# A change to a kernel

A Trainium2 kernel in Tile for eight cores. Each change is traced through the code before it is run; then its result is given, and at the end why.

## The inputs

From the reference program:

~~~python
kernel_name = 'mk_adj_resnorm_d2_adj_64_15752b'
def setup_float32(seed: int = 0):
    np.random.seed(seed)
    _w = jnp.asarray
    def _rec_inputs():
        import jax
        import jax.numpy as jnp
        _gk = jax.random.key(0)
        x = -0.0005207 + 1.001 * jax.random.normal(jax.random.fold_in(_gk, 1), (16, 1024, 64), jnp.float32)
        _w = (1.0 + jnp.arange(1024, dtype=jnp.float32)) ** -0.5
        _w = _w / _w.mean()
        _pij = jnp.clip(0.015625 * _w[:, None] * _w[None, :], 0.0, 1.0)
        _a = jax.random.uniform(jax.random.fold_in(_gk, 2), (1024, 1024)) < _pij
        _a = jnp.logical_or(_a, jnp.swapaxes(_a, -1, -2))
        _a = jnp.logical_or(_a, jnp.eye(1024, dtype=bool))
        _af = _a.astype(jnp.float32)
        _af = _af * jax.random.uniform(jax.random.fold_in(_gk, 3), (1024, 1024), jnp.float32, 0.05, 1)
        adj = _af
        return x, adj
    x, adj = _rec_inputs()
    def _L0_gnn_setup():
        import jax, jax.numpy as jnp
        import numpy as np
        B, N, C_IN, C_OUT = (16, 2048, 64, 64)
        key = jax.random.key(0)
        ks = jax.random.split(key, 7)
        scale = 1.0 / np.sqrt(C_IN)
        return {'x': jax.random.normal(ks[0], (B, N, C_IN), dtype=jnp.float32), 'adj': jax.random.uniform(ks[1], (N, N), dtype=jnp.float32), 'Wq': jax.random.normal(ks[2], (C_OUT, C_IN), dtype=jnp.float32) * scale, 'bq': jax.random.normal(ks[3], (C_OUT,), dtype=jnp.float32) * scale, 'Wk': jax.random.normal(ks[4], (C_OUT, C_IN), dtype=jnp.float32) * scale, 'bk': jax.random.normal(ks[5], (C_OUT,), dtype=jnp.float32) * scale, 'Wv': jax.random.normal(ks[6], (C_OUT, C_IN), dtype=jnp.float32) * scale}
    _L0_gnn_all = _L0_gnn_setup()
    _L0_gnn_in = {k: v for k, v in _L0_gnn_all.items() if k in ('Wq', 'bq', 'Wk', 'bk', 'Wv', )}
    del _L0_gnn_all
    def _L1_gnn_setup():
        import jax, jax.numpy as jnp
        import numpy as np
        B, N, IN_SIZE, K, OUT = (32, 2048, 64, 2, 64)
        NUM_MATRICES = 2 * K + 1
        key = jax.random.key(0)
        k1, k2, k3, k4 = jax.random.split(key, 4)
        inputs_and_state = jax.random.normal(k1, (B, N, IN_SIZE), dtype=jnp.float32)
        support0 = jax.random.uniform(k2, (N, N), dtype=jnp.float32) / N
        support1 = jax.random.uniform(k3, (N, N), dtype=jnp.float32) / N
        fan_in, fan_out = (IN_SIZE * NUM_MATRICES, OUT)
        std = 1.414 * np.sqrt(2.0 / (fan_in + fan_out))
        weight = jax.random.normal(k4, (fan_in, fan_out), dtype=jnp.float32) * std
        bias = jnp.zeros((OUT,), dtype=jnp.float32)
        return {'inputs_and_state': inputs_and_state, 'support0': support0, 'support1': support1, 'weight': weight, 'bias': bias}
    _L1_gnn_all = _L1_gnn_setup()
    _L1_gnn_in = {k: v for k, v in _L1_gnn_all.items() if k in ('weight', 'bias', )}
    del _L1_gnn_all
    return {
        "x": x,
        "adj": adj,
        "L0_gnn_Wq": _L0_gnn_in["Wq"],
        "L0_gnn_bq": _L0_gnn_in["bq"],
        "L0_gnn_Wk": _L0_gnn_in["Wk"],
        "L0_gnn_bk": _L0_gnn_in["bk"],
        "L0_gnn_Wv": _L0_gnn_in["Wv"],
        "L1_gnn_weight": _L1_gnn_in["weight"],
        "L1_gnn_bias": _L1_gnn_in["bias"],
    }
def setup_inputs():
    return {k: jnp.asarray(v).astype(jnp.bfloat16) for k, v in setup_float32(0).items()}
~~~

## The kernel

This version passes the check below.

~~~python
from concourse import mybir
import concourse.bass as bass
from concourse.masks import make_identity
F32 = mybir.dt.float32
BF = mybir.dt.bfloat16
ACT = mybir.ActivationFunctionType
ALU = mybir.AluOpType
AX = mybir.AxisListType
def input_shard_spec():
    return {"x": (("core_a", "core_b", "hbm"), None, None)}
def kernel(tc, ins, outs):
    nc = tc.nc
    E = mybir.EngineType
    with (
        tc.tile_pool(name="const", bufs=1) as cp,
        tc.tile_pool(name="data", bufs=1) as dp,
        tc.tile_pool(name="small", bufs=2) as sp,
        tc.tile_pool(name="psM", bufs=1, space=bass.MemoryType.PSUM) as psM,
    ):
        adjT = [dp.tile([128, 8, 4, 128], BF, name=f"adjT{half}") for half in range(2)]
        every = [dp.tile([128, 8, 512], BF, name=f"every{b}") for b in range(2)]
        with (
            tc.collective(replica_groups=[list(range(8))], shared_outs=[adjT[0][:], adjT[1][:], every[0][:], every[1][:]], sems=4) as cc,
            tc.manual_schedule(engines={E.PE, E.DVE, E.Activation, E.Pool}),
        ):
            body(tc, ins, outs, cc, cp, dp, sp, psM, adjT, every)
def body(tc, ins, outs, cc, cp, dp, sp, psM, adjT, every):
    nc = tc.nc
    x, adj = ins["x"], ins["adj"]
    wq, wk, bk, wv = (ins["L0_gnn_" + k] for k in ("Wq", "Wk", "bk", "Wv"))
    w1, b1 = ins["L1_gnn_weight"], ins["L1_gnn_bias"]
    out = outs[0]
    ident = cp.tile([128, 128], BF, name="ident")
    make_identity(nc, ident[:])
    x_sb = dp.tile([128, 2, 8, 64], BF, name="x_sb")
    wqk = cp.tile([64, 3, 64], BF, name="wqk")
    bk_sb = cp.tile([64, 1], BF, name="bk_sb")
    w1_sb = cp.tile([128, 5, 64], BF, name="w1_sb")
    bias_bc = cp.tile([128, 64], BF, name="bias_bc")
    adj_sb = dp.tile([128, 1024], BF, name="adj_sb")
    xv = x.rearrange("b (p t) c -> p b t c", t=8)
    nc.sync.dma_start(out=x_sb[:, 0], in_=xv[:, 0])
    nc.scalar.dma_start(out=wqk[:, 0, :], in_=wq[:, :])
    nc.scalar.dma_start(out=wqk[:, 1, :], in_=wk[:, :])
    nc.scalar.dma_start(out=bk_sb[:, 0:1], in_=bk[:].rearrange("(p f) -> p f", f=1))
    pid = nc.sync.partition_id()
    nc.sync.dma_start(out=adj_sb[:], in_=adj.rearrange("(p t) m -> p t m", t=8)[:, bass.ds(pid, 1), :].rearrange("p t m -> p (t m)"))
    nc.sync.dma_start(out=x_sb[:, 1], in_=xv[:, 1])
    nc.sync.dma_start(out=wqk[:, 2, :], in_=wv[:, :])
    nc.scalar.preload_act_table_set("natural_log_exp_and_others")
    w1v = w1.rearrange("(k c) o -> c k o", c=64)
    nc.gpsimd.dma_start(out=w1_sb[0:64], in_=w1v)
    nc.gpsimd.dma_start(out=w1_sb[64:128], in_=w1v)
    nc.gpsimd.dma_start(out=bias_bc[:], in_=b1[:].rearrange("(f c) -> f c", f=1).broadcast_to([128, 64]))
    cen = cp.tile([128, 128], BF, name="cen")
    nc.vector.memset(cen[:], 0.0)
    nc.vector.memset(cen[0:64, 0:64], -1.0 / 64)
    nc.vector.memset(cen[64:128, 64:128], -1.0 / 64)
    ones2 = cp.tile([128, 128], BF, name="ones2")
    nc.vector.memset(ones2[:], 0.0)
    nc.vector.memset(ones2[0:64, 0:64], 1.0 / 64)
    nc.vector.memset(ones2[64:128, 64:128], 1.0 / 64)
    onesblk = cp.tile([128, 2], BF, name="onesblk")
    nc.vector.memset(onesblk[:], 0.0)
    nc.vector.memset(onesblk[0:64, 0:1], 1.0 / 64)
    nc.vector.memset(onesblk[64:128, 1:2], 1.0 / 64)
    eps = cp.tile([128, 1], F32, name="eps")
    nc.vector.memset(eps[:], 1e-5)
    wvblk = cp.tile([128, 128], BF, name="wvblk")
    nc.vector.memset(wvblk[:], 0.0)
    w3blk = cp.tile([128, 3, 128], BF, name="w3blk")
    nc.vector.memset(w3blk[:], 0.0)
    nc.vector.tensor_add(cen[:], cen[:], ident[:])
    at = cp.tile([128, 128], BF, name="at")
    dvec = cp.tile([128, 1], F32, name="dvec")
    xt = [dp.tile([128, 512], BF, name=f"xt{b}") for b in range(2)]
    gt = [dp.tile([128, 1024], BF, name=f"gt{b}") for b in range(2)]
    v_sb = dp.tile([128, 8, 2, 64], BF, name="v_sb")
    negm = cp.tile([128, 16], F32, name="negm")
    ssum = cp.tile([128, 16], F32, name="ssum")
    rsum = cp.tile([128, 16], F32, name="rsum")
    Ex = dp.tile([128, 16, 1024], BF, name="Ex")
    us = dp.tile([128, 16, 64], BF, name="us")
    u_sb = dp.tile([128, 2, 8, 64], F32, name="u_sb")
    slot = dp.tile([128, 2, 512], BF, name="slot")
    P = {}
    def bank(tag, dtype=F32, shape=(128, 512)):
        return psM.tile(list(shape), dtype, name=tag)
    def transpose_x(b, pst):
        P["xt"] = pst
        for i in range(4):
            nc.tensor.transpose(pst[:, i, :], x_sb[:, b, 2 * i : 2 * i + 2, :].rearrange("p h c -> p (h c)"), ident[:])
    def xt_out(b):
        nc.vector.tensor_copy(xt[b][:], P["xt"][:].rearrange("a t p -> a (t p)"))
    def g_mm(b, h, psg):
        P["g", h] = psg
        nc.tensor.matmul(psg[:], lhsT=at[64 * h : 64 * h + 64, :], rhs=xt[b][64 * h : 64 * h + 64, :], start=True, stop=True)
    def g_out_act(b, h, lo, hi):
        nc.scalar.activation(gt[b][:, 512 * h + lo : 512 * h + hi], P["g", h][:, lo:hi], ACT.Identity, bias=dvec[:, 0:1])
    def g_out_dve(b, h, lo, hi):
        nc.vector.tensor_scalar(gt[b][:, 512 * h + lo : 512 * h + hi], P["g", h][:, lo:hi], dvec[:, 0:1], None, op0=ALU.add)
    def v_mm(b, tag):
        psv = P["v"] = bank(tag)
        for i in range(4):
            nc.tensor.matmul(psv[:, 128 * i : 128 * i + 128], lhsT=xt[b][:, 128 * i : 128 * i + 128], rhs=wvblk[:], start=True, stop=True, skip_group_check=True)
    def v_out(b):
        nc.scalar.copy(v_sb[:, :, b], P["v"][:].rearrange("p (t c) -> p t c", c=64))
    S = {}
    def s_mm(k):
        b, t = divmod(k, 8)
        S[k] = ps = psS.tile([128, 1024], F32, name="S")
        col = 512 * (t % 2) + 128 * (t // 2)
        for h in range(2):
            hs = slice(64 * h, 64 * h + 64)
            nc.tensor.matmul(ps[:, 512 * h : 512 * h + 512], lhsT=gt[b][hs, col : col + 128], rhs=xt[b][hs, :], start=True, stop=True)
    def s_max(k):
        nc.vector.tensor_reduce(negm[:, k : k + 1], S[k][:], axis=AX.X, op=ALU.max, negate=True)
    def s_exp(k):
        nc.scalar.activation(Ex[:, k, :], S[k][:], ACT.Exp, bias=negm[:, k : k + 1], accum_out=ssum[:, k : k + 1])
    with tc.tile_pool(name="ps0", bufs=1, space=bass.MemoryType.PSUM) as ps0:
        t0 = [ps0.tile([128, 4, 128], BF, name="b0"), *(ps0.tile([128, 512], F32, name=f"b{k}") for k in range(1, 6))]
        transpose_x(0, t0[0])
        xt_out(0)
        psw = t0[1]
        for h in range(2):
            hs = slice(64 * h, 64 * h + 64)
            nc.tensor.matmul(psw[hs, 0:128], lhsT=wqk[:, 1], rhs=wqk[:, 0].unsqueeze(1).broadcast_to([64, 2, 64]), start=True, stop=True, skip_group_check=True)
        nc.vector.tensor_copy(at[:], psw[:, 0:128])
        g_mm(0, 0, t0[4])
        g_mm(0, 1, t0[5])
        for h in range(2):
            hs = slice(64 * h, 64 * h + 64)
            nc.tensor.matmul(psw[hs, 192:193], lhsT=wqk[:, 0], rhs=bk_sb[:], start=True, stop=True, skip_group_check=True)
        nc.vector.tensor_copy(dvec[:], psw[:, 192:193])
        g_out_dve(0, 0, 0, 256)
        g_out_act(0, 1, 0, 256)
        g_out_dve(0, 0, 256, 512)
        def adj_block(half):
            pt = bank(("mm", "acc")[half], BF, (128, 4, 128))
            for t in range(4):
                nc.tensor.transpose(pt[:, t, :], adj_sb[:, 4 * half + t :: 8], ident[:])
            nc.scalar.copy(slot[:, half], pt[:].rearrange("m t n -> m (t n)"))
            if half == 0:
                g_out_act(0, 1, 256, 512)
            inc = cc.remote_dma_broadcast_einops(adjT[half][:].rearrange("m r t n -> m r (t n)"), slot[:, half], remote_sem=cc.sems[half], repeat="R p f -> S p R f")
            cc.wait_inc(cc.sems[half], inc, acquire=[adjT[half][:]])
        adj_block(0)
        for h in range(2):
            hs = slice(64 * h, 64 * h + 64)
            nc.tensor.matmul(psw[hs, 128:192], lhsT=wqk[:, 2], rhs=cen[0:64, 0:64], start=True, stop=True, skip_group_check=True)
        for h in range(2):
            hs = slice(64 * h, 64 * h + 64)
            nc.scalar.copy(wvblk[hs, hs], psw[hs, 128:192])
    psS_cm = tc.tile_pool(name="psS", bufs=3, space=bass.MemoryType.PSUM, reuse_waits="tile")
    psS = psS_cm.__enter__()
    s_mm(0)
    s_max(0)
    adj_block(1)
    s_mm(1)
    s_exp(0)
    v_mm(0, "mm")
    v_out(0)
    s_mm(2)
    w3 = cp.tile([128, 3, 64], F32, name="w3")
    w24 = cp.tile([128, 64], F32, name="w24")
    nc.gpsimd.tensor_add(w24[:], w1_sb[:, 2], w1_sb[:, 4])
    nc.gpsimd.tensor_add(w3[:, 0], w24[:], w24[:])
    nc.gpsimd.tensor_add(w3[:, 1], w1_sb[:, 1], w1_sb[:, 3])
    nc.gpsimd.tensor_sub(w3[:, 2], w1_sb[:, 0], w24[:])
    for h in range(2):
        hs = slice(64 * h, 64 * h + 64)
        nc.gpsimd.tensor_add(w3[hs, 2], w3[hs, 2], ident[hs, hs])
    w3m = cp.tile([128, 4], F32, name="w3m")
    bias_c = cp.tile([128, 64], BF, name="bias_c")
    def w3_means():
        nc.vector.tensor_reduce(w3m[:, 0:3], w3[:], axis=AX.X, op=ALU.add)
        nc.vector.tensor_reduce(w3m[:, 3:4], bias_bc[:], axis=AX.X, op=ALU.add)
        nc.vector.tensor_scalar_mul(w3m[:], w3m[:], 1.0 / 64)
        for k in range(3):
            for h in range(2):
                hs = slice(64 * h, 64 * h + 64)
                nc.gpsimd.tensor_scalar(w3blk[hs, k, hs], w3[hs, k], w3m[hs, k : k + 1], None, op0=ALU.subtract)
        nc.gpsimd.tensor_scalar(bias_c[:], bias_bc[:], w3m[:, 3:4], None, op0=ALU.subtract)
    ob = [dp.tile([128, 8, 64], BF, name=f"o{b}") for b in range(2)]
    biasb = bias_c[:].unsqueeze(1).broadcast_to([128, 8, 64])
    def w3_mm(dst, lhs, k, start):
        for i in range(4):
            nc.tensor.matmul(dst[:, 128 * i : 128 * i + 128], lhsT=lhs[:, 128 * i : 128 * i + 128], rhs=w3blk[:, k], start=start and i == 0, stop=False, skip_group_check=True)
    def a_blk(tn, tm):
        return adjT[tm // 4][:, tn, tm % 4, :]
    def u_mm(b, half, tag, part=None):
        if half == 0 and part != 1:
            P["u", b] = bank(tag)
        for tn in range(8) if part is None else range(4 * part, 4 * part + 4):
            for tm in range(4 * half, 4 * half + 4):
                nc.tensor.matmul(P["u", b][:, 64 * tn : 64 * tn + 64], lhsT=a_blk(tn, tm), rhs=v_sb[:, tm, b], start=tn == 0 and tm == 0, stop=tm == 7, skip_group_check=True)
    def u_out(b):
        nc.scalar.copy(u_sb[:, b].rearrange("p t c -> p (t c)"), P["u", b][:])
    def recip(lo, hi):
        nc.vector.reciprocal(rsum[:, lo:hi], ssum[:, lo:hi])
    def us_pool(k):
        nc.gpsimd.tensor_scalar(us[:, k], u_sb[:, k // 8, k % 8], rsum[:, k : k + 1], None, op0=ALU.mult)
    def hop(dst, rhs, tms, tns, start):
        for k, tn in enumerate(tns):
            for tm in tms:
                nc.tensor.matmul(dst[:, 64 * k : 64 * k + 64], lhsT=a_blk(tn, tm), rhs=rhs[:, tm], start=start and k == 0 and tm == 0, stop=tm == 7, skip_group_check=True)
    def ln2(b, pv, lo, hi):
        n = hi - lo
        sq2 = sp.tile([128, n, 64], F32, name=f"sq2_{n}")
        ss = sp.tile([128, n], F32, name=f"ss_{n}")
        l2 = sp.tile([128, n], F32, name=f"l2_{n}")
        rs2 = sp.tile([128, n], F32, name=f"rs2_{n}")
        pv = pv.rearrange("p (t c) -> p t c", c=64)
        nc.scalar.activation(sq2[:], pv, ACT.Square)
        yield
        nc.vector.tensor_reduce(ss[:], sq2[:], axis=AX.X, op=ALU.add)
        nc.scalar.activation(l2[:], ss[:], ACT.Ln, bias=eps[:, 0:1], scale=1.0 / 64)
        nc.scalar.activation(rs2[:], l2[:], ACT.Exp, scale=-0.5)
        yield
        nc.vector.tensor_tensor(ob[b][:, lo:hi], pv, rs2[:].unsqueeze(2).broadcast_to([128, n, 64]), op=ALU.mult)
        send(b, lo, hi)
        yield
    ov = out.rearrange("(r b) (p t) c -> b p r (t c)", b=2, t=8)
    def send(b, lo, hi):
        if hi < 8:
            return
        inc = cc.remote_dma_broadcast_einops(every[b][:], ob[b][:].rearrange("p t c -> p (t c)"), remote_sem=cc.sems[2 + b], repeat="R p f -> S p R f")
        cc.wait_inc(cc.sems[2 + b], inc, acquire=[every[b][:]])
    sq0 = dp.tile([128, 512], BF, name="sq0")
    lv0 = dp.tile([128, 512], F32, name="lv0")
    rs0 = dp.tile([128, 512], F32, name="rs0")
    xn0 = dp.tile([128, 512], BF, name="xn0")
    z20 = dp.tile([128, 8, 64], BF, name="z20")
    a0 = dp.tile([128, 8, 64], BF, name="a0")
    z20f = z20[:].rearrange("p t c -> p (t c)")
    a0f = a0[:].rearrange("p t c -> p (t c)")
    def av0(lo, hi):
        if lo == 0:
            P["acc0"] = bank("mm")
            nc.tensor.matmul(P["acc0"][:], lhsT=cen[:], rhs=xt[0][:], start=True, stop=False, skip_group_check=True)
        for k in range(lo, hi):
            for h in range(2):
                nc.tensor.matmul(P["acc0"][64 * h : 64 * h + 64, :], lhsT=us[:, k], rhs=Ex[:, k, 512 * h : 512 * h + 512], start=False, stop=k == 7, skip_group_check=True)
    def var0_mm():
        P["var0"] = bank("acc")
        nc.tensor.matmul(P["var0"][:], lhsT=ones2[:], rhs=sq0[:], start=True, stop=True)
    def rstd0_act():
        nc.scalar.activation(lv0[:], P["var0"][:], ACT.Ln, bias=eps[:, 0:1])
        nc.scalar.activation(rs0[:], lv0[:], ACT.Exp, scale=-0.5)
    def z20_mm():
        P["z20"] = bank("mm")
        w3_mm(P["z20"], xn0, 0, True)
    def a0_mm(part):
        if part == 0:
            P["a0"] = bank("acc")
            w3_mm(P["a0"], xn0, 1, True)
        hop(P["a0"][:, 256 * part : 256 * part + 256], z20, range(8), range(4 * part, 4 * part + 4), False)
    def y0_mm(part, tns=None):
        if part == 0:
            P["y0"] = bank("mm")
            nc.tensor.matmul(P["y0"][:], lhsT=ident[:], rhs=biasb, start=True, stop=False, skip_group_check=True)
            w3_mm(P["y0"], xn0, 2, False)
        for tn in tns or range(4):
            tn += 4 * part
            hop(P["y0"][:, 64 * tn : 64 * tn + 64], a0, range(8), [tn], False)
    def nop():
        pass
    def us_pools(lo, hi):
        for k in range(lo, hi):
            us_pool(k)
    fill = [
        (lambda: transpose_x(1, bank("acc", BF, (128, 4, 128))), nop, lambda: xt_out(1)),
        (lambda: (g_mm(1, 0, bank("mm")), v_mm(1, "acc")), lambda: v_out(1), lambda: g_out_dve(1, 0, 0, 512)),
        (lambda: u_mm(0, 0, "mm", 0), nop, nop),
        (lambda: (g_mm(1, 1, bank("acc")), u_mm(0, 0, "mm", 1)), lambda: g_out_act(1, 1, 0, 512), w3_means),
        (lambda: u_mm(1, 0, "acc"), nop, lambda: recip(0, 4)),
        (lambda: u_mm(0, 1, "mm"), lambda: u_out(0), nop),
        (lambda: u_mm(1, 1, "acc", 0), nop, lambda: (recip(4, 6), us_pools(0, 6))),
        (lambda: u_mm(1, 1, "acc", 1), lambda: u_out(1), lambda: (recip(6, 8), us_pools(6, 8))),
        (lambda: av0(0, 5), nop, nop),
        (lambda: av0(5, 8), lambda: nc.scalar.activation(sq0[:], P["acc0"][:], ACT.Square), nop),
        (var0_mm, rstd0_act, nop),
        (nop, nop, lambda: (nc.vector.tensor_tensor(xn0[:], P["acc0"][:], rs0[:], op=ALU.mult), recip(8, 10), us_pools(8, 10))),
        (z20_mm, nop, lambda: (nc.vector.tensor_copy(z20f, P["z20"][:]), recip(10, 11), us_pools(10, 11))),
        (lambda: a0_mm(0), nop, lambda: (recip(11, 12), us_pools(11, 12))),
        (lambda: a0_mm(1), lambda: nc.scalar.copy(a0f, P["a0"][:]), lambda: (recip(12, 14), us_pools(12, 14))),
        (lambda: y0_mm(0), nop, nop),
    ]
    for k in range(16):
        pe, act, dve = fill[k]
        pe()
        if k + 3 < 16:
            s_mm(k + 3)
        if k + 1 < 16:
            s_max(k + 1)
        dve()
        if k + 1 < 16:
            s_exp(k + 1)
        act()
    psS_cm.__exit__(None, None, None)
    with tc.tile_pool(name="psT", bufs=1, space=bass.MemoryType.PSUM, reuse_waits="tile") as psT:
        T = [psT.tile([128, 512], F32, name=f"t{k}") for k in range(6)]
        acc1 = [T[2], T[3]]
        psv, pz2, pz1, pz0 = T[4], T[5], T[0], T[1]
        def av1(k):
            for q in range(2):
                for h in range(2):
                    nc.tensor.matmul(acc1[q][64 * h : 64 * h + 64, 0:256], lhsT=us[:, k], rhs=Ex[:, k, 512 * h + 256 * q : 512 * h + 256 * q + 256], start=False, stop=k == 15, skip_group_check=True)
        for q in range(2):
            nc.tensor.matmul(acc1[q][:, 0:256], lhsT=cen[:], rhs=xt[1][:, 256 * q : 256 * q + 256], start=True, stop=False, skip_group_check=True)
        for k in range(8, 14):
            av1(k)
        for k in (14, 15):
            recip(k, k + 1)
            nc.vector.tensor_scalar(us[:, k], u_sb[:, 1, k - 8], rsum[:, k : k + 1], None, op0=ALU.mult)
            av1(k)
        y0_mm(1, range(0, 2))
        yc = dp.tile([128, 2, 256], BF, name="yc")
        sq = dp.tile([128, 2, 256], BF, name="sq")
        for q in range(2):
            nc.vector.tensor_copy(yc[:, 1 - q], acc1[1 - q][:, 0:256])
            nc.scalar.activation(sq[:, q], acc1[q][:, 0:256], ACT.Square)
        for i in range(4):
            nc.tensor.matmul(psv[:, 2 * i : 2 * i + 2], lhsT=sq[:, i // 2, 128 * (i % 2) : 128 * (i % 2) + 128], rhs=onesblk[:], start=True, stop=True, skip_group_check=True)
        ycf = yc[:].rearrange("p q n -> p (q n)")
        for k, pz in enumerate((pz2, pz1, pz0)):
            w3_mm(pz, ycf, k, True)
        y0_mm(1, range(2, 4))
        lnv = dp.tile([128, 8], F32, name="lnv")
        rstd = dp.tile([128, 8], F32, name="rstd")
        nc.scalar.activation(lnv[:], psv[:, 0:8], ACT.Ln, bias=eps[:, 0:1])
        nc.scalar.activation(rstd[:], lnv[:], ACT.Exp, scale=-0.5)
        l0 = ln2(0, P["y0"][:], 0, 8)
        next(l0)
        z2 = dp.tile([128, 8, 64], BF, name="z2")
        z1 = dp.tile([128, 8, 64], F32, name="z1")
        z0 = dp.tile([128, 8, 64], BF, name="z0")
        def z_out(dst, src, lo, hi):
            nc.vector.tensor_tensor(dst[:, lo:hi], src[:].rearrange("p (t c) -> p t c", c=64)[:, lo:hi], rstd[:, lo:hi].unsqueeze(2).broadcast_to([128, hi - lo, 64]), op=ALU.mult)
        z_out(z2, pz2, 0, 4)
        z_out(z2, pz2, 4, 8)
        pa = [T[2], T[3]]
        lo4, hi4 = range(4), range(4, 8)
        hop(pa[0], z2, lo4, lo4, True)
        hop(pa[1], z2, lo4, hi4, True)
        z_out(z1, pz1, 0, 8)
        hop(pa[0], z2, hi4, lo4, False)
        next(l0)
        a1 = dp.tile([128, 8, 64], BF, name="a1")
        def a1_out(g):
            nc.vector.tensor_tensor(a1[:, 4 * g : 4 * g + 4], pa[g][:, 0:256].rearrange("p (t c) -> p t c", c=64), z1[:, 4 * g : 4 * g + 4], op=ALU.add)
        a1_out(0)
        hop(pa[1], z2, hi4, hi4, False)
        a1_out(1)
        z_out(z0, pz0, 0, 8)
        next(l0)
        py = [T[4], T[5]]
        for g in range(2):
            nc.tensor.matmul(py[g][:, 0:256], lhsT=ident[:], rhs=bias_c[:].unsqueeze(1).broadcast_to([128, 4, 64]), start=True, stop=False, skip_group_check=True)
            hop(py[g], a1, lo4, (lo4, hi4)[g], False)
        l1 = [ln2(1, py[g][:, 0:256], 4 * g, 4 * g + 4) for g in range(2)]
        for g in range(2):
            nc.tensor.matmul(py[g][:, 0:256], lhsT=ident[:], rhs=z0[:, 4 * g : 4 * g + 4], start=False, stop=False, skip_group_check=True)
            hop(py[g], a1, hi4, (lo4, hi4)[g], False)
            next(l1[g])
        for _ in range(2):
            for g in range(2):
                next(l1[g])
    for b in range(2):
        nc.sync.dma_start(out=ov[b][:, 0:4], in_=every[b][:, 0:4])
        (nc.gpsimd if b == 0 else nc.scalar).dma_start(out=ov[b][:, 4:8], in_=every[b][:, 4:8])
~~~

## The check

Each version is built for the chip and then run in the instruction-level simulator with its race detector on. The run must end, and the outputs must be finite and agree with the reference within bounds. A version can fail by a data race, a semaphore race, a deadlock, NaN or inf, wrong values, a read of memory that it has not written, or a refusal by the build. The simulator fills memory that was never written with NaN and refuses most reads of bytes that still belong to an earlier tile. Tile gives a tile its slot at its first write; tiles of one tag take their slots in the order in which the code first writes them, while other ready work may be reordered; a deadlock over slots is found when the kernel is built. The race detector takes semaphore waits and drains, with what follows from them, as order. Queue order serves between TensorE's matmuls and transposes, except in the row-tile case below; on another engine it does not order a compute instruction's write after an earlier compute instruction's read, whatever the distance. It also counts as data races, when nothing orders them, two engines on one PSUM bank and 32-partition quadrant, reads included; two matmuls from different row tiles of one tiling mode into one bank and quadrant; and two Pool instructions in which different Q7 cores both read or both write the same 16 partitions, the cores being counted from each operand's start partition. A wait on an engine's compute instruction covers its earlier compute instructions. Most reads of SBUF or PSUM bytes last written under another tensor's name are refused, padding included.

## Change 1, to the kernel above

~~~diff
--- before.py
+++ after.py
@@ -1,5 +1,6 @@
 from concourse import mybir
 import concourse.bass as bass
+from concourse.libnrt import CoreAddress, get_dma_mask_from_physical, logical_to_physical_core_id
 from concourse.masks import make_identity
 F32 = mybir.dt.float32
 BF = mybir.dt.bfloat16
@@ -18,9 +19,9 @@
         tc.tile_pool(name="psM", bufs=1, space=bass.MemoryType.PSUM) as psM,
     ):
         adjT = [dp.tile([128, 8, 4, 128], BF, name=f"adjT{half}") for half in range(2)]
-        every = [dp.tile([128, 8, 512], BF, name=f"every{b}") for b in range(2)]
+        every = [dp.tile([128, 7, n], BF, name=f"every{k}") for k, n in enumerate((512, 256, 256))]
         with (
-            tc.collective(replica_groups=[list(range(8))], shared_outs=[adjT[0][:], adjT[1][:], every[0][:], every[1][:]], sems=4) as cc,
+            tc.collective(replica_groups=[list(range(8))], shared_outs=[adjT[0][:], adjT[1][:], *(e[:] for e in every)], sems=5) as cc,
             tc.manual_schedule(engines={E.PE, E.DVE, E.Activation, E.Pool}),
         ):
             body(tc, ins, outs, cc, cp, dp, sp, psM, adjT, every)
@@ -222,10 +223,17 @@
         yield
     ov = out.rearrange("(r b) (p t) c -> b p r (t c)", b=2, t=8)
     def send(b, lo, hi):
-        if hi < 8:
-            return
-        inc = cc.remote_dma_broadcast_einops(every[b][:], ob[b][:].rearrange("p t c -> p (t c)"), remote_sem=cc.sems[2 + b], repeat="R p f -> S p R f")
-        cc.wait_inc(cc.sems[2 + b], inc, acquire=[every[b][:]])
+        land = every[0 if b == 0 else 1 + lo // 4]
+        sem = cc.sems[2 + (0 if b == 0 else 1 + lo // 4)]
+        for arm in tc.SwitchCoreId(engines=[mybir.EngineType.Pool], n=128):
+            base, rank = arm.logical - arm.logical % 8, arm.logical % 8
+            phys = [logical_to_physical_core_id(base + r) for r in range(8)]
+            masks = [get_dma_mask_from_physical(phys[r], phys[0]) for r in range(8)]
+            to = CoreAddress.from_physical(phys[0])
+            if rank:
+                cc.remote_dma(land[:, rank - 1], ob[b][:, lo:hi].rearrange("p t c -> p (t c)"), remote_sem=sem, pid=to.pnc, routing_id=to.rid, dma_engine_mask=masks[rank])
+            else:
+                cc.wait_inc(sem, sum(m.bit_count() for m in masks[1:]), acquire=[land[:]])
     sq0 = dp.tile([128, 512], BF, name="sq0")
     lv0 = dp.tile([128, 512], F32, name="lv0")
     rs0 = dp.tile([128, 512], F32, name="rs0")
@@ -284,7 +292,7 @@
         (z20_mm, nop, lambda: (nc.vector.tensor_copy(z20f, P["z20"][:]), recip(10, 11), us_pools(10, 11))),
         (lambda: a0_mm(0), nop, lambda: (recip(11, 12), us_pools(11, 12))),
         (lambda: a0_mm(1), lambda: nc.scalar.copy(a0f, P["a0"][:]), lambda: (recip(12, 14), us_pools(12, 14))),
-        (lambda: y0_mm(0), nop, nop),
+        (nop, nop, nop),
     ]
     for k in range(16):
         pe, act, dve = fill[k]
@@ -314,7 +322,7 @@
             recip(k, k + 1)
             nc.vector.tensor_scalar(us[:, k], u_sb[:, 1, k - 8], rsum[:, k : k + 1], None, op0=ALU.mult)
             av1(k)
-        y0_mm(1, range(0, 2))
+        y0_mm(0)
         yc = dp.tile([128, 2, 256], BF, name="yc")
         sq = dp.tile([128, 2, 256], BF, name="sq")
         for q in range(2):
@@ -325,7 +333,7 @@
         ycf = yc[:].rearrange("p q n -> p (q n)")
         for k, pz in enumerate((pz2, pz1, pz0)):
             w3_mm(pz, ycf, k, True)
-        y0_mm(1, range(2, 4))
+        y0_mm(1)
         lnv = dp.tile([128, 8], F32, name="lnv")
         rstd = dp.tile([128, 8], F32, name="rstd")
         nc.scalar.activation(lnv[:], psv[:, 0:8], ACT.Ln, bias=eps[:, 0:1])
@@ -366,6 +374,9 @@
         for _ in range(2):
             for g in range(2):
                 next(l1[g])
-    for b in range(2):
-        nc.sync.dma_start(out=ov[b][:, 0:4], in_=every[b][:, 0:4])
-        (nc.gpsimd if b == 0 else nc.scalar).dma_start(out=ov[b][:, 4:8], in_=every[b][:, 4:8])
+    for arm in tc.SwitchCoreId(engines=[mybir.EngineType.SP], n=128):
+        if arm.logical % 8 == 0:
+            for b, lo, hi, land in ((0, 0, 8, every[0]), (1, 0, 4, every[1]), (1, 4, 8, every[2])):
+                cols = slice(64 * lo, 64 * hi)
+                nc.sync.dma_start(out=ov[b][:, 0:1, cols], in_=ob[b][:, lo:hi].rearrange("p t c -> p (t c)").unsqueeze(1))
+                nc.sync.dma_start(out=ov[b][:, 1:8, cols], in_=land[:])
~~~

### Trace

1. Hunks in order.
 - Import: `CoreAddress`, `get_dma_mask_from_physical`, `logical_to_physical_core_id`.
 - `every`: two tiles [128, 8, 512] become three, [128, 7, 512] and twice [128, 7, 256]. `shared_outs` lists five buffers; `sems` goes 4 to 5.
 - `send`: the broadcast to all eight cores becomes a `SwitchCoreId` on Pool. Ranks 1 to 7 send to rank 0; rank 0 waits. The `hi < 8` return goes.
 - `fill[15]` loses `y0_mm(0)`.
 - In the psT part, `y0_mm(1, range(0, 2))` becomes `y0_mm(0)`, and `y0_mm(1, range(2, 4))` becomes `y0_mm(1)`. Tag "mm", tiles `a0`, `xn0`, `bias_c`.
 - The final stores become a `SwitchCoreId` on SP, in which only rank 0 stores.

2. Space. Per partition the old landing buffers take 2 × 8 × 512 × 2 = 16384 bytes. The new ones take 7168 + 3584 + 3584 = 14336. SBUF use falls by 2 KiB, so no fit question arises.

3. Indices of `send`. The calls are (0, 0, 8), (1, 0, 4) and (1, 4, 8).
 - For b=0, `land` is `every[0]` and the semaphore is `sems[2]`.
 - For b=1, lo=0: `every[1]`, `sems[3]`. For lo=4: `every[2]`, `sems[4]`. Five semaphores, indices 0 to 4, with `sems[0]` and `sems[1]` still used by `adj_block`.
 - Sources: `ob[0][:, 0:8]` flattens to [128, 512]; `ob[1][:, 0:4]` to [128, 256]. Destination `land[:, rank - 1]` is [128, 512] or [128, 256]. Rank 1 writes row 0, rank 4 row 3, rank 7 row 6. Shapes match, and the seven destinations are disjoint.

4. Can a wait pass early, with one sender's increments filling in for another's? The wait is `sum(m.bit_count() for m in masks[1:])`, all seven senders' totals, on a semaphore used by one transfer phase. The Trainium skill says that each participating SDMA engine posts its +1 after its own data, and that only the full count means that everything has landed. The sender passes `dma_engine_mask=masks[rank]`, and rank 0 computes the same list from the same `phys`. If increments equal mask bits, the full sum is reachable only when all have landed, so no intermediate value satisfies it. Whether `remote_dma` posts exactly one increment per mask bit is not printed; the names agree with it.

5. Does Pool deadlock? On rank 0, Pool blocks in `wait_inc` at `send(0, 0, 8)`. What follows on Pool? The `us_pools` calls end at k=13 in `fill[14]`, and us 14 and 15 are computed on DVE. `w3_means` ran in `fill[3]`. So later Pool work is only the two further sends. Rank 0's PE, DVE and Activation need nothing from Pool after that. Ranks 1 to 7 wait for no reply from rank 0 here. No cycle across cores is visible.

6. Source reads. `send` follows the `tensor_tensor` that writes `ob[b][:, lo:hi]` on DVE; Tile derives that dependency for an instruction in the switch. `send(1, 0, 4)` reads columns 0 to 3 of the t axis while DVE may write 4 to 7 of the same tile: disjoint bytes. Nothing writes `ob` again afterwards.

7. May a remote write arrive before rank 0 owns its landing bytes? All three `every` tiles are in `shared_outs`, declared before the body, and held in the bufs=1 pool `dp` under distinct names. No other tile uses them. Each sender also had to receive rank 0's `adjT` block before computing, so rank 0 is already running.

8. The moved `y0_mm(0)`. It takes `bank("mm")`, whose earlier tenant is z20, read by the DVE `tensor_copy(z20f, ...)` in `fill[12]`. The slot's release waits for that reader. It reads `a0`, copied by Activation in `fill[14]`; `P["a0"]` lies in "acc". The first matmul has start=True over the full 512 columns; later ones accumulate. Does `psT` overlap it? psM holds two banks and psT six, eight in total.

9. Coverage of y0. `y0_mm(0)` does tn 0 to 3 and `y0_mm(1)`, with tns None, does `range(4)` plus 4, so 4 to 7. Previously (1, 0..1) and (1, 2..3) gave the same columns. Between the two calls PE writes `psv`, pz2, pz1 and pz0, which are other banks, so a `first_mm` there does not clear y0's bits. `ln2(0, P["y0"])` starts after both calls in code order and waits on PE.

10. Row tiles: y0 matmuls use K=128, as do bias and w3, so no two row tiles meet in that bank. The `av1` matmuls use 64-partition column tiles with K=128 in T[2] and T[3], unchanged.

11. Stores. `ov[b][:, 0:1, cols]` is [128, 1, 512] for b=0 and matches the `unsqueeze(1)` source. `ov[b][:, 1:8, cols]` is [128, 7, 512] or [128, 7, 256] and matches `land[:]`. Row r of `ov` is rank r, and rank r sits in `land` row r − 1, so 1:8 is right. The b=1 columns 0:256 and 256:512 do not overlap.

12. Is the SP read of `land` ordered after the arrival? `wait_inc(..., acquire=[land[:]])` records land as acquired on Pool in rank 0's arm, and the SP load of the same tile follows it in the trace. The arms differ: a sender arm has no wait. On rank 0 the only arm taken has it, and the SP arm that reads runs only on rank 0, so the executed wait precedes the executed read. How Tile balances ticks between arms is unseen.

13. Ranks 1 to 7 write no `out`. Would that leave NaN in a compared output? Before, each core stored all 16 batches, so each core's copy was full. Which copies are compared is not printed; `input_shard_spec` speaks only of x. The gathered copy on rank 0 is complete: 8 ranks × 2 batches. This is the largest open point.

14. Weighing. The riskiest new access is SP's read of `land[:]` on rank 0, closed by `cc.wait_inc(sem, sum(m.bit_count() for m in masks[1:]), acquire=[land[:]])`. The moved matmuls, shapes and semaphore counts close. What stays open is the comparison on other ranks (finite only if their copies are not judged) and the builder's treatment of differing arms. No printed line shows a fault, so the forecast is that it should pass, with E the nearest alternative.

Verdict before the run: it passes the check (chance of passing: 66 in 100).

### Result

The version passed the check.

## Why change 1 passed

A near version read memory that it had not written, or went out of bounds:

~~~text
concourse.bass_interp.WorkerFailure: Worker process crashed during simulation: 2 (exit code 1), 3 (exit code 1), 4 (exit code 1), 5 (exit code 1), 6 (exit code 1), 7 (exit code 1), 8 (exit code 1)
Worker 2 raised RuntimeError: Attempt to read data for sbuf tensor every0_108 (id: 8) accessed memory that's uninitialized
(The other workers' errors are in this exception's `raised`, and on stderr.)
~~~

From that version to this one:

~~~diff
--- before.py
+++ after.py
@@ -235,7 +235,4 @@
             else:
                 cc.wait_inc(sem, sum(m.bit_count() for m in masks[1:]), acquire=[land[:]])
-        cols = slice(64 * lo, 64 * hi)
-        nc.sync.dma_start(out=ov[b][:, 0:1, cols], in_=ob[b][:, lo:hi].rearrange("p t c -> p (t c)").unsqueeze(1))
-        nc.sync.dma_start(out=ov[b][:, 1:8, cols], in_=land[:])
     sq0 = dp.tile([128, 512], BF, name="sq0")
     lv0 = dp.tile([128, 512], F32, name="lv0")
@@ -378,2 +375,8 @@
             for g in range(2):
                 next(l1[g])
+    for arm in tc.SwitchCoreId(engines=[mybir.EngineType.SP], n=128):
+        if arm.logical % 8 == 0:
+            for b, lo, hi, land in ((0, 0, 8, every[0]), (1, 0, 4, every[1]), (1, 4, 8, every[2])):
+                cols = slice(64 * lo, 64 * hi)
+                nc.sync.dma_start(out=ov[b][:, 0:1, cols], in_=ob[b][:, lo:hi].rearrange("p t c -> p (t c)").unsqueeze(1))
+                nc.sync.dma_start(out=ov[b][:, 1:8, cols], in_=land[:])
~~~

The riskiest place is the read of the landing tiles: only rank 0 is ever sent anything into `every`. In `send`, the `if rank:` arms push `ob[b][:, lo:hi]` to `phys[0]`, so on ranks 1 to 7 no bytes of `every` are written. `if arm.logical % 8 == 0:` around the final `nc.sync.dma_start` pairs is the line that keeps it right: only rank 0 reads `land[:]`.

The near version issued `nc.sync.dma_start(out=ov[b][:, 1:8, cols], in_=land[:])` after the switch in `send`, with no guard, on every core. Its message fits: workers 2 to 8, seven of eight, failed, and worker 2 read uninitialized `every0`. Worker 1, the one spared, is likely rank 0.

On rank 0 the data order comes from `cc.wait_inc(sem, ..., acquire=[land[:]])`. The call only declares that the semaphore will gain a count, and executes nothing itself. Later reads of `land` on that core wait for the declared count, and a read after the join waits for the largest count over the arms. The count is the sum of the seven senders' mask bits, so all seven rows have landed. Coverage is complete: `every` row r − 1 goes to `ov` row r, and row 0 comes from rank 0's own `ob`.

On a chip. No chip run of this version is shown, and a pass in the simulator leaves that open.

The trace in hindsight. The forecast was right. Steps 3, 11 and 12 carried it: disjoint rows, matching store shapes, and the read confined to rank 0.

Step 5 is false in "Pool blocks in `wait_inc`": the call has no `block_collective=True`, so it only declares a count and holds no engine. The absence of a deadlock stands, more simply. Step 12 is false in "the executed wait precedes the executed read": the declaration executes nothing; the SP store that reads `land` itself waits for the count.

Steps 4 and 12 left open the increments per mask bit and the differing arms; the pass and the join rule settle these for the simulator. Step 13's doubt about ranks 1 to 7 storing nothing is settled by the pass. The recounted bytes, 16384 and 14336, hold.

To carry over. When a broadcast to all cores becomes a gather to one, check that every read of the landing buffer is confined to the receiving core, and that the receiver's declared count sums all senders before that read.
